# A change to a kernel

A Trainium2 kernel in raw Bass for eight cores. Each change is traced through the code before it is run; then its result is given, and at the end why.

## The inputs

The reference program's inputs, by name, type and shape, before any split over the cores:

~~~text
x: float32 [64, 128, 128]
adj: float32 [128, 128]
L0_gnn_Wg0: float32 [128, 128]
L0_gnn_bg0: float32 [128]
L0_gnn_Wg1: float32 [128, 128]
L0_gnn_bg1: float32 [128]
L0_gnn_Wih: float32 [4, 512, 128]
L0_gnn_Whh: float32 [4, 512, 128]
L0_gnn_bih: float32 [4, 512]
L0_gnn_bhh: float32 [4, 512]
L1_gnn_W1: float32 [128, 128]
L1_gnn_b1: float32 [128]
L1_gnn_W2: float32 [128, 128]
L1_gnn_b2: float32 [128]
L2_gnn_W: float32 [3, 128, 128]
L2_gnn_bias: float32 [128]
L3_gnn_Wqkv: float32 [128, 384]
L3_gnn_Wo: float32 [128, 128]
~~~

## The kernel

This version passes the check below. Parts that the changes do not touch are left out, as marked.

~~~python
from contextlib import ExitStack
import concourse.bass as bass
from concourse import mybir
F32 = mybir.dt.float32
ALU = mybir.AluOpType
ACT = mybir.ActivationFunctionType
AX = mybir.AxisListType
CORES = 8
N = 128
GB = 4
LANES = 2
GW = GB * N
SKIPS = 4
PTS = 8
H = N // 2
SEG = 16
BLOCK = 8
REFINE = 2
LN_EPS = 1e-5
NEG = -1e30
TINY = 1e-30
SPLIT = 1e-10
ZERO = 1e-8
LEAST = 1e-17
NONE = 1e-31
RESCALE = 4
SUMS_ON_VECTOR = N // 2
E2_MIN = 1e-14
CLUSTER = 0.25
GUARD = 1e-24
CLIP = 1e15
REC_MAX = 1e7
CUT = N // 8
EPS_LAPACK = 2.0 ** -24
NSTEP = N - 2
WIDTH = 4.0
FIRST_STEP = WIDTH / (N * PTS)
def build(nc, x, adj, Wg0, bg0, Wg1, bg1, Wih, Whh, bih, bhh, W1, b1, W2, b2, W3, b3, Wqkv, Wo, out):
    B = x.shape[0]
    assert B == LANES * GB
    T = B * N
    with ExitStack() as ctx:
        sbuf = lambda name, shape: ctx.enter_context(nc.sbuf_tensor(name, shape, F32))
        sem = lambda name: ctx.enter_context(nc.semaphore(name))
        bank = [ctx.enter_context(nc.psum_tensor(f"bank{i}", [128, 512], F32)) for i in range(8)]
        ident, ones, below, beside = (sbuf(n, [N, N]) for n in ("ident", "ones", "below", "beside"))
        iota_f, from_end = sbuf("iota_f", [N, N]), sbuf("from_end", [N, N])
        half_ident, off_diag = sbuf("half_ident", [N, N]), sbuf("off_diag", [N, N])
# ... lines 49 to 53 left out
        chosen = ctx.enter_context(nc.sbuf_tensor("chosen", [N, 8], mybir.dt.uint32))
        lap, deg_row, hs = sbuf("lap", [N, N]), sbuf("deg_row", [N, N]), sbuf("hs", [N, 8])
        BQ = sbuf("BQ", [N, 2, N])
# ... lines 57 to 66 left out
        QT = sbuf("QT", [N, N])
# ... lines 68 to 75 left out
        PAIRS = SEG // 2
# ... lines 77 to 82 left out
        QFB = sbuf("QFB", [N, 2, N])
        RFB = sbuf("RFB", [N, 2, N])
        gam, onehot, dxs = sbuf("gam", [N, N]), sbuf("onehot", [N, N]), sbuf("dxs", [N, N])
        zdn, zup, zt = sbuf("zdn", [N, N]), sbuf("zup", [N, N]), sbuf("zt", [N, N])
        AU, E, rec = sbuf("AU", [N, N]), sbuf("E", [N, N]), sbuf("rec", [N, N])
        es, sg = sbuf("es", [N, 64]), sbuf("sg", [N, 64])
        VT, U, UT = sbuf("VT", [N, N]), sbuf("U", [N, N]), sbuf("UT", [N, N])
# ... lines 90 to 97 left out
        NPG = 4 * SKIPS
# ... lines 99 to 112 left out
        G = matrices[:, 0:H // 2 * 8 * PTS].rearrange("p (j r c d f) -> p j r c d f", r=2, c=2, d=2, f=PTS)
        G2 = matrices[:, 0:4 * N].rearrange("p (j r c d) -> p j r c d", r=2, c=2, d=2)
        BLOCKS, ROWS = N // BLOCK, BLOCK + 4
# ... lines 116 to 125 left out
        e_vec, e_ten, e_pool = sem("e_vec"), sem("e_ten"), sem("e_pool")
# ... lines 127 to 134 left out
        NA = ("agg", "lin", "lin1", "mix")
# ... lines 136 to 142 left out
        lam_in, lam_out, vec_signed, vt_ready, eig_done = (sem(n) for n in
            ("lam_in", "lam_out", "vec_signed", "vt_ready", "eig_done"))
        vec_ready, rf_in, rf_AU, rf_S, rf_C, rf_UE, rf_EU, rf_chain = (sem(n) for n in
            ("vec_ready", "rf_in", "rf_AU", "rf_S", "rf_C", "rf_UE", "rf_EU", "rf_chain"))
        rf_gamma, basis_done, basis_copied, basis_squared = (sem(n) for n in
            ("rf_gamma", "basis_done", "basis_copied", "basis_squared"))
        NB = ("back", "agg", "lin", "lout", "spec", "split0", "split1", "split2", "mixs", "xT", "qk", "val", "score",
# ... lines 150 to 153 left out
        LN = [{n: sem(f"ln{i}_{n}") for n in ("in", "stat", "aggr", "ve", "rstd", "shift", "out")} for i in range(4)]
        first_out, out_stored = sem("first_out"), sem("out_stored")
        FUNC = {0: ACT.Sigmoid, 1: ACT.Sigmoid, 2: ACT.Tanh, 3: ACT.Sigmoid}
        ORDER = {3: (0, 2, 3), 4: (0, 2, 1, 3)}
        lanes = range(LANES)
        FIRST, SECOND = range(GB // 2), range(GB // 2, GB)
# ... lines 160 to 165 left out
        FILL_FROM, PIECES = 4, {"agg": GB, "lin": 2 * GB, "lin1": 2 * GB, "mix": GB}
# ... lines 167 to 171 left out
        WEIGHTS_FROM, PER_WEIGHT = at + 4, 3
        SETUPS = 3
# ... lines 174 to 181 left out
        CMP_BEFORE = 4
        def windows(p, L, s):
            v4 = hid[:, :].rearrange("p (b t) -> p b t", t=N)[:, L * GB:(L + 1) * GB, 0:N // p * p]
            return v4.rearrange("p b (w q) -> p b w q", q=p)[:, :, :, s]
# ... lines 186 to 213 left out
        def _(act):
            act.wait_ge(rows_done, 1)
            act.activation(rows_row[:, :], bank[6][0:1, 0:N], ACT.Copy).then_inc(rows_read, 1)
            def take_up(name, L):
                k, func = {"agg": (0, ACT.Copy), "lin": (1, ACT.Relu), "lin1": (0, ACT.Copy), "mix": (1, ACT.Relu)}[name]
                src = bank_conv(L, k)[:, :]
                dst = {"agg": aggA[L][:, :], "lin": linA[L], "lin1": lin1A[L], "mix": hid[:, L * GW:(L + 1) * GW]}[name]
                act.wait_ge(pA[name], L + 1)
                act.activation(dst, by_graph(src) if name.startswith("lin") else src, func).then_inc(rA[name], 1)
            def take_weight(i):
                if i < 8:
# ... lines 225 to 255 left out
            act.wait_ge(qt_done, 1)
            act.activation(QT[:, :], bank[7][:, N:2 * N], ACT.Copy).then_inc(qt_read, 1)
            act.wait_ge(levels_set, 1)
            act.activation(G[:, PAIRS:H // 2, 0, 0, :, :], spread_n(slice(PAIRS, H // 2)), ACT.Copy).then_inc(levels_spread, 1)
            def tanh(q, p, w, L):
                act.wait_ge(c_done, LANES * q + L + 1)
                act.activation(tanhc[L][:, 0:w], cell[L][:, 0:w], ACT.Tanh).then_inc(tanh_done, 1)
# ... lines 263 to 277 left out
            def first_norm(L):
                act.wait_ge(LN[0]["shift"], L + 1)
                for b in range(GB):
                    ins = act.activation(X1[L][:, b, :], bank1(L, 0)[:, b * N:(b + 1) * N], ACT.Identity,
                                         bias=shift[L][:, b:b + 1], scale=rstd[0][L][:, b:b + 1])
                ins.then_inc(LN[0]["out"], 1)
            first_norm(0)
            act.wait_ge(basis_done, 1)
            act.activation(zt[:, :], bank[1][:, 0:N], ACT.Copy).then_inc(basis_copied, 1)
            act.wait_ge(basis_copied, 1)
            act.activation(onehot[:, :], zt[:, :], ACT.Square).then_inc(basis_squared, 1)
            first_norm(1)
            def evac(src_bank, name, dst, k, L, func=ACT.Copy, **kw):
                act.wait_ge(pB[name], L + 1)
                act.activation(dst[L], by_graph(src_bank(L, k)[:, :]), func, **kw).then_inc(rB[name], 1)
            def exponentials(L):
                for b in range(GB):
                    if b in (FIRST[0], SECOND[0]):
                        act.wait_ge(sm_max, 2 * L + b // len(FIRST) + 1)
                    ins = act.activation(SC[L][:, b, :], SC[L][:, b, :], ACT.Exp, bias=smax[L][:, b:b + 1],
                                         accum_out=ssum[L][:, b:b + 1])
                ins.then_inc(sm_exp, 1)
# ... lines 300 to 325 left out
        def _(pool):
# ... lines 327 to 353 left out
            pool.wait_ge(e_pool, 3)
            pool.tensor_tensor(adj3T[:, 2 * N:3 * N], adjT[:, :], adj3T[:, 0:N], ALU.subtract).then_inc(e_pool, 1)
            pool.wait_ge(e_pool, 4)
            pool.tensor_tensor(adj3T[:, 2 * N:3 * N], adj3T[:, 2 * N:3 * N], adj3T[:, N:2 * N], ALU.subtract)\
# ... lines 358 to 363 left out
            def root(i, L):
                pool.wait_ge(LN[i]["ve"], L + 1)
                pool.tensor_tensor(rstd[i][L][:, :], ve[i][L][:, :], nhalf[:, 0:GB], ALU.pow).then_inc(LN[i]["rstd"], 1)
# ... lines 367 to 385 left out
        def _(pe):
            pe.wait_ge(const_ready, 6)
            pe.wait_ge(ld_adj, 16)
            pe.transpose(bank[0][:, 0:N], adj_sb[:, :], ident[:, :]).then_inc(e_ten, 1)
            pe.wait_ge(e_vec, 9)
            pe.matmul(bank[1][:, 0:N], ones[:, :], deg_row[:, :], start=True, stop=True).then_inc(e_ten, 1)
            pe.wait_ge(e_vec, 11)
            pe.transpose(bank[0][:, 0:N], lap[:, :], ident[:, :]).then_inc(e_ten, 1)
            pe.matmul(bank[6][0:1, 0:N], ones[:, 0:1], adjT[:, :], start=True, stop=True).then_inc(rows_done, 1)
            pe.wait_ge(e_vec, 14)
            pe.matmul(bank[7][:, 0:N], BQ[:, 0, 0:1].broadcast_to([N, N]), ident[:, :], start=True, stop=True)\
                .then_inc(e_ten, 1)
            pe.wait_ge(rows_read, 1)
            def convolutions():
# ... lines 400 to 436 left out
            def weights(i):
# ... lines 438 to 453 left out
                elif i == 9:
                    pe.wait_ge(wt_read, 6)
                    pe.matmul(bank_conv(0, 1)[:, 0:NPG], b_nat[:, 0, :], ident[0:NPG, 0:NPG], start=True, stop=False)
                    pe.matmul(bank_conv(0, 1)[:, 0:NPG], b_nat[:, 1, :], ident[0:NPG, 0:NPG], start=False, stop=True)\
                        .then_inc(setup_done, 1)
                else:
                    pe.wait_ge(wt_read, 8)
                    pe.wait_ge(setup_read, 1)
# ... lines 462 to 465 left out
            for k in range(NSTEP):
                q = k + 1
                z = 2 if k % RESCALE == RESCALE - 1 else 1
                pe.wait_ge(w_ready, k + 1)
                pe.matmul(bank_y[k % 2][:, q:N], prod[:, z:z + 1].broadcast_to([N, N]), BQ[:, 0, q:N], start=True, stop=True)\
                    .then_inc(y_done, 1)
                if k >= FILL_FROM:
                    next(conv, None)
                if k + 1 in weight_at:
                    weights(weight_at[k + 1])
# ... lines 476 to 481 left out
            for q, (p, s, nw, ng, n0) in enumerate(stages):
                w = GB * nw
                if q == CMP_BEFORE:
                    pe.wait_ge(cmp_ready, 1)
                    pe.matmul(bank[3][:, 0:N], ones[:, :], gam[:, :], start=True, stop=True).then_inc(cmp_summed, 1)
                    pe.wait_ge(cmp_ready, 2)
                    pe.matmul(bank[3][:, N:N + 1], gam[:, :], ones[:, 0:1], start=True, stop=True)
                    pe.matmul(bank[3][:, N + 1:N + 1 + PTS], onehot[:, :], cnt[:, :], start=True, stop=True)\
                        .then_inc(cmp_summed, 1)
# ... lines 491 to 505 left out
                            pe.matmul(out_k[k], WhhT[:, 4 * (p - 1) + gate, :], hprev[L][:, 0:w],
                                      start=False, stop=True).then_inc(gate_done, 1)
            pe.wait_ge(gate_read, gates_before)
            for L in lanes:
                pe.wait_ge(hid_copied, L + 1)
                for b in range(GB):
                    o = bank1(L, 0)[:, b * N:(b + 1) * N]
                    pe.matmul(o, HS[L][:, b, :], ident[:, :], start=True, stop=False)
                    mm = pe.matmul(o, ident[:, :], xs[L][:, b, :], start=False, stop=True)
                mm.then_inc(pB["back"], 1)
            def keep_clock(times, spare=1):
                for _ in range(times):
                    pe.matmul(bank[spare][:, 0:N], ident[:, :], ident[:, :], start=True, stop=True)
            pe.wait_ge(vec_ready, 1)
            pe.transpose(bank[3][:, 0:N], zt[:, :], ident[:, :]).then_inc(e_ten, 1)
            pe.wait_ge(lam_in, 1)
            pe.matmul(bank[7][:, 0:N], ones[:, :], deg_row[:, :], start=True, stop=True).then_inc(lam_out, 1)
            pe.wait_ge(vt_ready, 1)
            pe.matmul(bank[4][:, 0:N], QT[:, :], VT[:, :], start=True, stop=True).then_inc(e_ten, 1)
            pe.matmul(bank[5][:, 0:N], VT[:, :], QT[:, :], start=True, stop=True).then_inc(e_ten, 1)
            for r in range(REFINE):
                last = r == REFINE - 1
                pe.wait_ge(rf_in, 3 * r + 1)
                pe.matmul(bank[4][:, 0:N], lap[:, :], U[:, :], start=True, stop=True).then_inc(rf_AU, 1)
                pe.matmul(bank[3][:, 0:N], U[:, :], U[:, :], start=True, stop=True).then_inc(rf_S, 1)
                if last:
                    pe.matmul(bank[1][:, 0:N], U[:, :], BQ[:, 1, :], start=True, stop=True).then_inc(basis_done, 1)
                pe.wait_ge(rf_in, 3 * r + 2)
                pe.matmul(bank[5][:, 0:N], U[:, :], AU[:, :], start=True, stop=True).then_inc(rf_C, 1)
                pe.wait_ge(rf_gamma, r + 1)
                if not last:
                    pe.matmul(bank[4][:, 0:N], UT[:, :], gam[:, :], start=True, stop=False)
                pe.matmul(bank[6][:, 0:N], gam[:, :], UT[:, :], start=True, stop=False)
                pe.wait_ge(rf_in, 3 * r + 3)
                if not last:
                    pe.matmul(bank[4][:, 0:N], UT[:, :], E[:, :], start=False, stop=True).then_inc(rf_UE, 1)
                pe.matmul(bank[6][:, 0:N], E[:, :], UT[:, :], start=False, stop=True).then_inc(rf_EU, 1)
            keep_clock(4, 3)
            pe.wait_ge(vec_signed, 1)
            pe.transpose(bank[4][:, 0:N], UT[:, :], ident[:, :]).then_inc(e_ten, 1)
            pe.wait_ge(eig_done, 1)
            pe.wait_ge(e_pool, 6)
            def each(banks, name, k, L, lhsT, rhs, waits):
                for s in waits:
                    pe.wait_ge(s, L + 1)
                for b in range(GB):
                    o = banks(L, k)[:, b * N:(b + 1) * N]
                    if rhs is None:
                        mm = pe.transpose(o, lhsT[L][:, b, :], ident[:, :])
                    else:
                        mm = pe.matmul(o, lhsT[L][:, b, :], rhs(b), start=True, stop=True)
                mm.then_inc(pB[name], 1)
            def whole(banks, name, k, L, lhsT, src, waits):
                for s in waits:
                    pe.wait_ge(s, L + 1)
                pe.matmul(banks(L, k)[:, :], lhsT, flat(src[L]), start=True, stop=True).then_inc(pB[name], 1)
            adj_k = lambda k: (lambda b: adj3T[:, k * N:(k + 1) * N])
            def split(k, L):
                banks, place = ((bank2, 0), (bank2, 1), (bank1, 1))[k]
                each(banks, f"split{k}", place, L, X3, adj_k(k), [LN[1]["out"]])
            def mix_split(L):
                for k in range(3):
                    pe.wait_ge(rB[f"split{k}"], L + 1)
                for b in range(GB):
                    for k, Y in enumerate((Y0, Y1, Y2)):
                        mm = pe.matmul(bank2(L, 1)[:, b * N:(b + 1) * N], Y[L][:, b, :], W3_sb[:, k, :],
                                       start=k == 0, stop=k == 2)
                mm.then_inc(pB["mixs"], 1)
# ... lines 574 to 579 left out
            for L in lanes:
                whole(bank1, "spec", 0, L, UT[:, :], P2, [rB["lout"]])
            keep_clock(16)
            for k in range(3):
                split(k, 0)
# ... lines 585 to 589 left out
            def query_key(L):
                whole(bank2, "qk", 1, L, Wqk[:, :], XT, [rB["xT"]])
            def value(L):
                each(bank2, "val", 0, L, XT, lambda b: Wvo[:, :], [])
            def score(L):
                each(bank2, "score", 1, L, XM, lambda b: XT[L][:, b, :], [rB["qk"]])
            def attend_T(L):
                each(bank2, "attT", 0, L, SC, None, [sm_exp, rB["val"]])
            def attend(L):
                each(bank2, "att", 1, L, Y0, lambda b: VV[L][:, b, :], [rB["attT"]])
            each(bank2, "xT", 0, 0, X2, None, [LN[2]["out"]])
            query_key(0)
            value(0)
            score(0)
            each(bank2, "xT", 0, 1, X2, None, [LN[2]["out"]])
            query_key(1)
            value(1)
            attend_T(0)
            score(1)
            attend(0)
            keep_clock(8)
            attend_T(1)
            keep_clock(3)
            attend(1)
        @block.vector
        def _(v):
            n = [0]
            def step(ins):
                n[0] += 1
                ins.then_inc(e_vec, 1)
                v.wait_ge(e_vec, n[0])
# ... lines 621 to 623 left out
            step(v.scalar_tensor_tensor(lap[:, :], adj_sb[:, :], 1.0, ident[:, :], ALU.mult, ALU.mult,
                                        accum_out=hs[:, 2:3]))
            v.wait_ge(e_ten, 1)
            step(v.tensor_reduce(hs[:, 1:2], bank[0][:, 0:N], AX.X, ALU.add))
            step(v.scalar_tensor_tensor(hs[:, 5:6], hs[:, 0:1], hs[:, 1:2], hs[:, 2:3], ALU.add, ALU.subtract))
            step(v.tensor_scalar(hs[:, 3:4], hs[:, 5:6], TINY, None, ALU.max))
            step(v.tensor_copy(adjT[:, :], bank[0][:, 0:N]))
            step(v.scalar_tensor_tensor(lap[:, :], ident[:, :], hs[:, 5:6], adj_sb[:, :], ALU.mult, ALU.subtract))
            v.wait_ge(e_pool, 1)
            step(v.scalar_tensor_tensor(hs[:, 6:7], hs[:, 5:6], 0.0, hs[:, 4:5], ALU.is_gt, ALU.mult))
            step(v.tensor_scalar(deg_row[:, :], ident[:, :], hs[:, 6:7], None, ALU.mult))
            step(v.tensor_scalar(lap[:, :], lap[:, :], hs[:, 6:7], None, ALU.mult))
            v.wait_ge(e_ten, 2)
            step(v.tensor_tensor(lap[:, :], lap[:, :], bank[1][:, 0:N], ALU.mult))
            Bm, Q = BQ[:, 0, :], BQ[:, 1, :]
            step(v.tensor_copy(Q, ident[:, :]))
            v.wait_ge(e_ten, 3)
            step(v.tensor_tensor(lap[:, :], lap[:, :], bank[0][:, 0:N], ALU.add))
            step(v.scalar_tensor_tensor(Bm, lap[:, :], 0.5, beside[:, :], ALU.mult, ALU.add))
            step(v.tensor_scalar(lap[:, :], lap[:, :], 0.5, None, ALU.mult))
            v.memset(E_rep[:, N - 1:N], 0.0)
            for P in (polys, poly1):
# ... lines 646 to 650 left out
            v.memset(inv_gam[:, 0:1], 1.0)
            v.wait_ge(e_ten, 4)
            v.tensor_copy(xrow[0][:, :], bank[7][:, 0:N]).then_inc(x_ready, 1)
            own_count = 0
            def own(ins):
                nonlocal own_count
                own_count += 1
                ins.then_inc(hh_own, 1)
                return own_count
            def update_Q(x_q, k):
                v.wait_ge(upd_ready, k + 1)
                return own(v.scalar_tensor_tensor(Q[:, k + 1:N], x_q, upd[:, 1:2], Q[:, k + 1:N], ALU.mult, ALU.add))
            def update_B(x_q, k):
                v.scalar_tensor_tensor(Bm[:, k + 1:N], x_q, upd[:, 0:1], Bm[:, k + 1:N], ALU.mult, ALU.add)\
                    .then_inc(B_updated, 1)
            for k in range(NSTEP):
# ... lines 667 to 700 left out
                at_bv = own(v.scalar_tensor_tensor(minus_bv, norm2[:, :], half_turned, sumsq[:, :], ALU.mult, ALU.subtract))
                v.wait_ge(hh_own, at_signs)
                ins = v.scalar_tensor_tensor(beta, flipped, -0.5, norm2[:, :], ALU.add, ALU.mult)
                beta_made = (beta_set, k // RESCALE + 1) if rescale else (hh_own, own_count + 1)
# ... lines 705 to 755 left out
            v.tensor_scalar(level_n[:, 0, 1:N], NE2[:, 0:N - 1], E2_MIN, -1.0, ALU.max, ALU.mult)
            v.tensor_scalar(level_n[:, 1, :], NE2[:, ::-1], E2_MIN, -1.0, ALU.max, ALU.mult).then_inc(levels_set, 1)
            v.memset(es[:, 2:3], FIRST_STEP)
            step(v.tensor_scalar(es[:, 3:4], iota_p[:, :], WIDTH / N, es[:, 0:1], ALU.mult, ALU.add))
# ... lines 760 to 793 left out
                def __init__(self, sem):
                    self.sem, self.c = sem, 0
                def __call__(self, ins):
                    self.c += 1
                    ins.then_inc(self.sem, 1)
                    v.wait_ge(self.sem, self.c)
                def mark(self, ins):
                    self.c += 1
                    ins.then_inc(self.sem, 1)
                    return self.c
                def need(self, mark):
                    v.wait_ge(self.sem, mark)
                def end(self):
                    v.sem_clear(range(self.sem.num, self.sem.num + 1))
            def sweep(lstm_slots):
# ... lines 809 to 828 left out
                SEGS = H // SEG
                def neighbours(s_, half):
                    levels = slice(SEG // 2 * half, SEG // 2 * (half + 1))
                    lower, upper = (polys[:, s_, 1 + i + levels.start:1 + i + levels.stop, :] for i in range(2))
                    return v.tensor_tensor(cmpb[:, :, :].rearrange("p (s t d) f -> p s t (d f)", t=SEG, d=2)[:, s_, levels, :],
                                           lower, upper, ALU.mult)
                for i in range(5):
                    build(0, i)
                for s_ in range(SEGS):
                    P = polys[:, s_, :, :]
# ... lines 839 to 903 left out
            link.end()
            v.tensor_scalar(gam[:, :], iota_f[:, :], cnt[:, 0:1], None, ALU.is_ge).then_inc(cmp_ready, 1)
            next(lstm)
            next(lstm)
# ... lines 908 to 919 left out
            EARLY, LATE = (4, 5, 6, 7), (11, 12, 13, 14)
# ... lines 921 to 966 left out
            SEGMENTS = N // SEG
            UPPER, LOWER = (1, SEG // 2 + 2), (SEG // 2 + 2, SEG + 2)
            def guarded(s_):
                return link.mark(v.tensor_scalar(rpoly1[:, s_, 1:SEG + 2, :], poly1[:, s_, 1:SEG + 2, :], GUARD, None, ALU.add))
            def inverted(s_, levels):
                rp = rpoly1[:, s_, levels[0]:levels[1], :]
                return link.mark(v.reciprocal(rp, rp))
            def ratios(d, forth, segs):
                out = (QFB if forth else RFB)[:, d, ::1 if d == 0 else -1].rearrange("p (s t) -> p s t", t=SEG)[:, segs, :]
                here, following = slice(1, SEG + 1), slice(2, SEG + 2)
                over, under = (following, here) if forth else (here, following)
                return link.mark(v.tensor_tensor(out, poly1[:, segs, over, d], rpoly1[:, segs, under, d], ALU.mult))
            HALF = slice(0, SEGMENTS // 2)
            for s_ in range(SEGMENTS):
                P, start, half = poly1[:, s_, :, :], poly1[:, s_, 0:2, :], poly1[:, s_, BLOCK:BLOCK + 2, :]
                def block_terms(i):
                    return link.mark(v.tensor_tensor(
                        terms8[:, :, :, :], G8[:, 2 * s_ + i, 0:BLOCK, :, :],
                        P[:, BLOCK * i:BLOCK * i + 2, :].unsqueeze(1).broadcast_to([N, BLOCK, 2, 2]), ALU.mult))
                def block_state(i):
                    return link.mark(v.tensor_tensor(P[:, BLOCK * i + 2:BLOCK * i + BLOCK + 2, :], terms8[:, :, 0, :],
                                                     terms8[:, :, 1, :], ALU.add))
# ... lines 989 to 1003 left out
                link.need(at_state)
                at_mags = link.mark(v.scalar_tensor_tensor(mags[:, :, 0:2], half, -1.0, half, ALU.mult, ALU.max))
                at_terms = block_terms(1)
                link.need(at_mags)
                at_mag = link.mark(v.scalar_tensor_tensor(mags[:, 0, 0:2], mags[:, 0, 0:2], TINY, mags[:, 1, 0:2],
                                                          ALU.max, ALU.max))
                if s_ >= SEGMENTS - 2:
                    ratios(s_ % 2, False, HALF)
                link.need(at_terms)
                at_state = block_state(1)
                if s_ < SEGMENTS - 1:
                    link.need(at_mag)
                    at_scale = link.mark(v.reciprocal(scl[:, 0:2], mags[:, 0, 0:2]))
                if s_ > 0:
                    at_lower = inverted(s_ - 1, LOWER)
            REST = slice(SEGMENTS // 2, SEGMENTS)
# ... lines 1020 to 1025 left out
            link.need(at_forth)
            at_less = link.mark(v.tensor_tensor(gam[:, :], QFB[:, 1, :], dxs[:, :], ALU.subtract))
            ratios(0, False, REST)
            link.need(at_less)
            link(v.tensor_tensor(gam[:, :], gam[:, :], QFB[:, 0, :], ALU.add))
            at_sizes = link.mark(v.scalar_tensor_tensor(zt[:, :], gam[:, :], -1.0, gam[:, :], ALU.mult, ALU.max))
            at_clipped = link.mark(v.tensor_scalar(RFB[:, :, :], RFB[:, :, :], CLIP, -CLIP, ALU.min, ALU.max))
            link.need(at_sizes)
            at_least = link.mark(v.tensor_reduce(es[:, 8:9], zt[:, :], AX.X, ALU.min))
            link.need(at_clipped)
            v.scalar_tensor_tensor(AU[:, 1:N], RFB[:, 1, 1:N], -1.0, E_rep[:, 0:N - 1], ALU.mult, ALU.mult)
            link.need(at_least)
            at_smallest = link.mark(v.scalar_tensor_tensor(zt[:, :], zt[:, :], es[:, 8:9], from_end[:, :], ALU.is_le, ALU.mult))
            v.scalar_tensor_tensor(E[:, 0:N - 1], RFB[:, 0, 0:N - 1], -1.0, E_rep[:, 0:N - 1], ALU.mult, ALU.mult)
            link.need(at_smallest)
            link(v.tensor_reduce(es[:, 9:10], zt[:, :], AX.X, ALU.max))
            link(v.tensor_scalar(onehot[:, :], from_end[:, :], es[:, 9:10], None, ALU.is_equal))
            link.mark(v.tensor_tensor_scan(zdn[:, 1:N], AU[:, 1:N], onehot[:, 1:N], onehot[:, 0:1], ALU.mult, ALU.add))
            link.mark(v.tensor_tensor_scan(zup[:, N - 2::-1], E[:, N - 2::-1], onehot[:, N - 2::-1],
                                                   onehot[:, N - 1:N], ALU.mult, ALU.add))
            v.tensor_copy(zdn[:, 0:1], onehot[:, 0:1])
            at_ends = link.mark(v.tensor_copy(zup[:, N - 1:N], onehot[:, N - 1:N]))
            v.scalar_tensor_tensor(from_end[:, :], gam[:, :], 1.0, onehot[:, :], ALU.mult, ALU.mult, accum_out=es[:, 12:13])
            link.need(at_ends)
            link(v.tensor_tensor(zdn[:, :], zdn[:, :], onehot[:, :], ALU.subtract))
            link(v.tensor_tensor(zt[:, :], zdn[:, :], zup[:, :], ALU.add))
            v.scalar_tensor_tensor(gam[:, :], zt[:, :], 1.0, zt[:, :], ALU.mult, ALU.mult,
                                   accum_out=es[:, 10:11]).then_inc(z2_done, 1)
            def norm_stats(i, src, L, graphs=range(GB)):
                v.wait_ge(LN[i]["in"], L + 1)
                for b in graphs:
                    ins = v.bn_stats(stats[L][:, b, :], src[L][:, b, :])
                if GB - 1 in graphs:
                    ins.then_inc(LN[i]["stat"], 1)
            def first_stats(L, graphs):
                v.wait_ge(pB["back"], L + 1)
                for b in graphs:
                    ins = v.bn_stats(stats[L][:, b, :], bank1(L, 0)[:, b * N:(b + 1) * N])
                if GB - 1 in graphs:
                    ins.then_inc(LN[0]["stat"], 1)
            def norm_shift(i, L):
                v.wait_ge(LN[i]["rstd"], L + 1)
                v.scalar_tensor_tensor(shift[L][:, :], mv[i][L][:, :, 0], -1.0, rstd[i][L][:, :], ALU.mult, ALU.mult)\
                    .then_inc(LN[i]["shift"], 1)
            def norm_aggr(i, L):
                v.wait_ge(LN[i]["stat"], L + 1)
                for b in range(GB):
                    ins = v.bn_aggr(mv[i][L][:, b, :], stats[L][:, b, :])
                ins.then_inc(LN[i]["aggr"], 1)
            def norm_eps(i, L):
                v.wait_ge(LN[i]["aggr"], L + 1)
                v.tensor_scalar(ve[i][L][:, :], mv[i][L][:, :, 1], LN_EPS, None, ALU.add).then_inc(LN[i]["ve"], 1)
            def norm_scale(i, src, dst, L, graphs=range(GB)):
                v.wait_ge(LN[i]["rstd"], L + 1)
                for b in graphs:
                    ins = v.tensor_scalar(dst[L][:, b, :], src[L][:, b, :], mv[i][L][:, b, 0:1],
                                          rstd[i][L][:, b:b + 1], ALU.subtract, ALU.mult)
                if GB - 1 in graphs:
                    ins.then_inc(LN[i]["out"], 1)
            lam_row = bank[7][:, 0:N]
            couplings = E_rep[:, CUT - 1:N - 1:CUT]
            sgn_E, sums, half_sgn_v, quarters, halves, torn, least_torn, sign = (
                sg[:, i:j] for i, j in ((0, 7), (7, 14), (14, 21), (21, 25), (25, 27), (27, 30), (30, 31), (31, 32)))
            right_quarter, right_half, cut_holds = (chosen[:, i:j] for i, j in ((0, 2), (2, 3), (3, 6)))
            link = Link(rf_chain)
            v.wait_ge(z2_done, 1)
            link.mark(v.reciprocal(es[:, 13:14], es[:, 10:11]))
            at_sign_E = link.mark(v.tensor_scalar(sgn_E, couplings, 0.0, 2.0, ALU.is_ge, ALU.mult))
            first_stats(0, range(1))
            link.need(at_sign_E - 1)
            at_shift = link.mark(v.tensor_tensor(es[:, 13:14], es[:, 13:14], es[:, 12:13], ALU.mult))
            link.need(at_sign_E)
            at_sign_E = link.mark(v.tensor_scalar(sgn_E, sgn_E, -1.0, None, ALU.add))
            link.need(at_shift)
            at_shift = link.mark(v.tensor_scalar(es[:, 13:14], es[:, 13:14], es[:, 2:3], es[:, 18:19], ALU.min, ALU.max))
            v.wait_ge(root_done, 1)
            v.tensor_scalar(zt[:, :], zt[:, :], es[:, 11:12], None, ALU.mult).then_inc(vec_ready, 1)
            link.need(at_shift)
            link(v.tensor_tensor(es[:, 5:6], es[:, 13:14], es[:, 5:6], ALU.add))
            v.tensor_scalar(deg_row[:, :], ident[:, :], es[:, 5:6], es[:, 14:15], ALU.mult, ALU.mult).then_inc(lam_in, 1)
            at_lam = link.mark(v.tensor_tensor(es[:, 16:17], es[:, 5:6], es[:, 14:15], ALU.mult))
            v.wait_ge(e_ten, 5)
            v.tensor_copy(VT[:, :], bank[3][:, 0:N]).then_inc(vt_ready, 1)
            first_stats(0, range(1, GB))
            link.need(at_lam)
            v.wait_ge(lam_out, 1)
            at_differences = link.mark(v.tensor_scalar(rec[:, :], lam_row, es[:, 16:17], GUARD, ALU.subtract, ALU.add))
            at_least = link.mark(v.tensor_scalar(least_torn, lam_row[:, N - 1:N], 8 * EPS_LAPACK / 2 ** 0.5, es[:, 15:16],
                                                 ALU.mult, ALU.mult))
            v.wait_ge(e_ten, 6)
            v.tensor_copy(U[:, :], bank[4][:, 0:N]).then_inc(rf_in, 1)
            norm_aggr(0, 0)
            for r in range(REFINE):
                v.wait_ge(rf_in, 3 * r + 1)
                at_Ulam = link.mark(v.tensor_tensor(zdn[:, :], U[:, :], lam_row, ALU.mult))
                if r == 0:
                    link.need(at_differences)
                    link.mark(v.reciprocal(rec[:, 0:H], rec[:, 0:H]))
                    v.wait_ge(e_ten, 7)
                    at_UT = link.mark(v.tensor_copy(UT[:, :], bank[5][:, 0:N]))
                else:
                    v.wait_ge(rf_EU, r)
                    at_UT = link.mark(v.tensor_tensor(UT[:, :], UT[:, :], bank[6][:, 0:N], ALU.add))
                    first_stats(1, SECOND)
                v.wait_ge(rf_AU, r + 1)
                link.need(at_Ulam)
                v.tensor_tensor(AU[:, :], bank[4][:, 0:N], zdn[:, :], ALU.subtract).then_inc(rf_in, 1)
                if r == 0:
                    norm_eps(0, 0)
                    at_rec = link.mark(v.reciprocal(rec[:, H:N], rec[:, H:N]))
                v.wait_ge(rf_S, r + 1)
                v.scalar_tensor_tensor(gam[:, :], bank[3][:, 0:N], -0.5, half_ident[:, :], ALU.mult, ALU.add)\
                    .then_inc(rf_gamma, 1)
                if r == 0:
                    link.need(at_rec)
                    at_rec = link.mark(v.tensor_scalar(rec[:, :], rec[:, :], REC_MAX, -REC_MAX, ALU.min, ALU.max))
                    link.need(at_rec)
                else:
                    norm_aggr(0, 1)
                    norm_eps(0, 1)
                    v.wait_ge(basis_copied, 1)
                    at_sums = link.mark(v.tensor_tensor(sums, zt[:, CUT:N:CUT], sgn_E, ALU.mult))
                    link.need(at_sums)
                    at_sums = link.mark(v.tensor_tensor(sums, sums, zt[:, CUT - 1:N - 1:CUT], ALU.add))
                v.wait_ge(rf_C, r + 1)
                at_E = link.mark(v.tensor_tensor(E[:, :], bank[5][:, 0:N], rec[:, :], ALU.mult))
                if r > 0:
                    link.need(at_sums)
                    at_torn = link.mark(v.tensor_tensor(torn, sums[:, 1:6:2], couplings[:, 1:6:2], ALU.mult))
                link.need(at_E)
                at_square = link.mark(v.tensor_tensor(zup[:, :], E[:, :], E[:, :], ALU.mult))
                v.wait_ge(rf_gamma, r + 1)
                at_E = link.mark(v.tensor_tensor(E[:, :], E[:, :], gam[:, :], ALU.subtract))
                link.need(at_square)
                at_near = link.mark(v.scalar_tensor_tensor(zup[:, :], zup[:, :], CLUSTER ** 2, off_diag[:, :], ALU.is_le,
                                                           ALU.mult))
                if r > 0:
                    link.need(at_torn)
                    at_torn = link.mark(v.tensor_tensor(torn, torn, torn, ALU.mult))
                link.need(at_E)
                link.need(at_near)
                v.tensor_tensor(E[:, :], E[:, :], zup[:, :], ALU.mult).then_inc(rf_in, 1)
                if r == 0:
                    link.need(at_least)
                    at_least = link.mark(v.tensor_tensor(least_torn, least_torn, least_torn, ALU.mult))
                    norm_shift(0, 0)
                    first_stats(1, FIRST)
                    v.wait_ge(rf_UE, r + 1)
                    v.tensor_tensor(U[:, :], U[:, :], bank[4][:, 0:N], ALU.add).then_inc(rf_in, 1)
            v.wait_ge(basis_squared, 1)
            at_quarters = link.mark(v.tensor_reduce(quarters, onehot[:, :].rearrange("p (q i) -> p q i", q=4), AX.X, ALU.add))
            at_signs = link.mark(v.tensor_scalar(half_sgn_v, sums, 0.0, 0.5, ALU.is_ge, ALU.subtract))
            link.need(at_torn)
            link.need(at_least)
            at_holds = link.mark(v.tensor_tensor(cut_holds, torn, least_torn.broadcast_to([N, 3]), ALU.is_gt))
            link.need(at_quarters)
            at_right = link.mark(v.tensor_tensor(right_quarter, quarters[:, 1::2], quarters[:, 0::2], ALU.is_gt))
            at_halves = link.mark(v.tensor_tensor(halves, quarters[:, 0::2], quarters[:, 1::2], ALU.add))
            link.need(at_signs)
            link.need(at_right)
            at_first = link.mark(v.copy_predicated(half_sgn_v[:, 0::4], right_quarter, half_sgn_v[:, 2::4]))
            link.need(at_halves)
            at_right = link.mark(v.tensor_tensor(right_half, halves[:, 1:2], halves[:, 0:1], ALU.is_gt))
            link.need(at_holds)
            link.need(at_first)
            link(v.copy_predicated(half_sgn_v[:, 0::4], cut_holds[:, 0::2], half_sgn_v[:, 1::4]))
            link.need(at_right)
            link(v.copy_predicated(half_sgn_v[:, 0:1], right_half, half_sgn_v[:, 4:5]))
            link(v.copy_predicated(half_sgn_v[:, 0:1], cut_holds[:, 1:2], half_sgn_v[:, 3:4]))
            at_sign = link.mark(v.tensor_scalar(sign, half_sgn_v[:, 0:1], -2.0, None, ALU.mult))
            link.need(at_UT)
            link.need(at_sign)
            at_signed = link.mark(v.tensor_scalar(zdn[:, :], UT[:, :], sign, None, ALU.mult))
            norm_shift(0, 1)
            v.wait_ge(rf_EU, REFINE)
            link.need(at_signed)
            v.scalar_tensor_tensor(UT[:, :], bank[6][:, 0:N], sign, zdn[:, :], ALU.mult, ALU.add).then_inc(vec_signed, 1)
            v.wait_ge(e_ten, 8)
            v.tensor_copy(U[:, :], bank[4][:, 0:N]).then_inc(eig_done, 1)
            v.wait_ge(eig_done, 1)
            v.wait_ge(ld_w, 16 * 8)
            link(v.tensor_reduce(es[:, 59:60], U[:, :], AX.X, ALU.add))
            v.tensor_scalar(U_b2[:, :], b2_rep[:, :], es[:, 59:60], None, ALU.mult).then_inc(eig_done, 1)
            def add_up(name, i, banks, k, src, dst, bias, L):
                v.wait_ge(pB[name], L + 1)
                v.wait_ge(bias, L + 1)
                v.tensor_tensor(dst[L], by_graph(banks(L, k)[:, :]), src[L], ALU.add).then_inc(LN[i]["in"], 1)
                norm_stats(i, dst, L)
            def spread(i, L):
                norm_aggr(i, L)
                norm_eps(i, L)
            add_up("spec", 1, bank1, 0, X1, X1, bias2_added, 0)
            spread(1, 0)
# ... lines 1219 to 1226 left out
            for L in lanes:
# ... lines 1228 to 1231 left out
                v.wait_ge(pB["score"], L + 1)
                halves_of = lambda a: [a[:, g[0]:g[-1] + 1] for g in (FIRST, SECOND)]
                for h, (scores, masked, least) in enumerate(zip(*map(halves_of, (by_graph(bank2(L, 1)[:, :]), SC[L],
                                                                                 smax[L])))):
                    v.scalar_tensor_tensor(masked, scores, N ** -0.5, mask[:, :].unsqueeze(1).broadcast_to([N, GB // 2, N]),
                                           ALU.mult, ALU.add).then_inc(sm_in, 1)
                    v.wait_ge(sm_in, 2 * L + h + 1)
                    v.tensor_reduce(least, masked, AX.X, ALU.max, negate=True).then_inc(sm_max, 1)
            def weigh(L):
                v.wait_ge(sm_exp, L + 1)
                v.reciprocal(srec[L][:, :], ssum[L][:, :]).then_inc(sm_rec, 1)
            def attended(L):
                v.wait_ge(sm_rec, L + 1)
                v.wait_ge(pB["att"], L + 1)
                for b in range(GB):
                    ins = v.scalar_tensor_tensor(X2[L][:, b, :], bank2(L, 1)[:, b * N:(b + 1) * N],
                                                 srec[L][:, b:b + 1], X2[L][:, b, :], ALU.mult, ALU.add)
                ins.then_inc(LN[3]["in"], 1)
            def last_shift(L):
                v.wait_ge(LN[3]["rstd"], L + 1)
                v.scalar_tensor_tensor(shift[L][:, :], mv[3][L][:, :, 0], -1.0, rstd[3][L][:, :], ALU.mult, ALU.mult)\
                    .then_inc(LN[3]["shift"], 1)
# ... lines 1254 to 1261 left out
            spread(3, 1)
            norm_scale(3, X2, OUTB, 0, SECOND)
            last_shift(1)
            norm_scale(3, X2, OUTB, 1, SECOND)
SPLIT_INPUT = "x"
INPUTS = ("x", "adj", "L0_gnn_Wg0", "L0_gnn_bg0", "L0_gnn_Wg1", "L0_gnn_bg1", "L0_gnn_Wih", "L0_gnn_Whh", "L0_gnn_bih",
          "L0_gnn_bhh", "L1_gnn_W1", "L1_gnn_b1", "L1_gnn_W2", "L1_gnn_b2", "L2_gnn_W", "L2_gnn_bias", "L3_gnn_Wqkv",
          "L3_gnn_Wo")
def kernel(**inputs):
# ... lines 1271 to 1277 left out
    for name in INPUTS:
        whole = np.ascontiguousarray(inputs[name])
        parts = [whole[c * graphs:(c + 1) * graphs] if name == SPLIT_INPUT else whole for c in range(CORES)]
        for in_map, part in zip(in_maps, parts):
            in_map[f"in_{name}"] = np.ascontiguousarray(part)
        args.append(nc.dram_tensor(f"in_{name}", parts[0].shape, mybir.dt.from_np(whole.dtype), kind="ExternalInput").ap())
    args.append(nc.dram_tensor("out", (graphs, N, N), F32, kind="ExternalOutput").ap())
# ... lines 1285 to 1288 left out
~~~

## The check

Each version is built for the chip and then run in the instruction-level simulator with its race detector on. The run must end, and the outputs must be finite and agree with the reference within bounds. A version can fail by a data race, a semaphore race, a deadlock, NaN or inf, wrong values, a read of memory that it has not written, or a refusal by the build. The simulator fills memory that was never written with NaN and refuses most reads of bytes that still belong to an earlier tile.

## Change 1, to the kernel above

~~~diff
--- before.py
+++ after.py
@@ -518,20 +518,23 @@
                     pe.matmul(bank[spare][:, 0:N], ident[:, :], ident[:, :], start=True, stop=True)
             pe.wait_ge(vec_ready, 1)
             pe.transpose(bank[3][:, 0:N], zt[:, :], ident[:, :]).then_inc(e_ten, 1)
+            pe.wait_ge(vt_ready, 1)
+            pe.matmul(bank[4][:, 0:N], QT[:, :], VT[:, :], start=True, stop=True).then_inc(e_ten, 1)
             pe.wait_ge(lam_in, 1)
             pe.matmul(bank[7][:, 0:N], ones[:, :], deg_row[:, :], start=True, stop=True).then_inc(lam_out, 1)
-            pe.wait_ge(vt_ready, 1)
-            pe.matmul(bank[4][:, 0:N], QT[:, :], VT[:, :], start=True, stop=True).then_inc(e_ten, 1)
             pe.matmul(bank[5][:, 0:N], VT[:, :], QT[:, :], start=True, stop=True).then_inc(e_ten, 1)
             for r in range(REFINE):
                 last = r == REFINE - 1
                 pe.wait_ge(rf_in, 3 * r + 1)
                 pe.matmul(bank[4][:, 0:N], lap[:, :], U[:, :], start=True, stop=True).then_inc(rf_AU, 1)
-                pe.matmul(bank[3][:, 0:N], U[:, :], U[:, :], start=True, stop=True).then_inc(rf_S, 1)
                 if last:
                     pe.matmul(bank[1][:, 0:N], U[:, :], BQ[:, 1, :], start=True, stop=True).then_inc(basis_done, 1)
+                else:
+                    pe.matmul(bank[3][:, 0:N], U[:, :], U[:, :], start=True, stop=True).then_inc(rf_S, 1)
                 pe.wait_ge(rf_in, 3 * r + 2)
                 pe.matmul(bank[5][:, 0:N], U[:, :], AU[:, :], start=True, stop=True).then_inc(rf_C, 1)
+                if last:
+                    pe.matmul(bank[3][:, 0:N], U[:, :], U[:, :], start=True, stop=True).then_inc(rf_S, 1)
                 pe.wait_ge(rf_gamma, r + 1)
                 if not last:
                     pe.matmul(bank[4][:, 0:N], UT[:, :], gam[:, :], start=True, stop=False)
@@ -540,9 +543,10 @@
                 if not last:
                     pe.matmul(bank[4][:, 0:N], UT[:, :], E[:, :], start=False, stop=True).then_inc(rf_UE, 1)
                 pe.matmul(bank[6][:, 0:N], E[:, :], UT[:, :], start=False, stop=True).then_inc(rf_EU, 1)
-            keep_clock(4, 3)
+            keep_clock(8, 3)
             pe.wait_ge(vec_signed, 1)
             pe.transpose(bank[4][:, 0:N], UT[:, :], ident[:, :]).then_inc(e_ten, 1)
+            keep_clock(3, 3)
             pe.wait_ge(eig_done, 1)
             pe.wait_ge(e_pool, 6)
             def each(banks, name, k, L, lhsT, rhs, waits):
@@ -1084,8 +1088,8 @@
                     ins.then_inc(LN[i]["out"], 1)
             lam_row = bank[7][:, 0:N]
             couplings = E_rep[:, CUT - 1:N - 1:CUT]
-            sgn_E, sums, half_sgn_v, quarters, halves, torn, least_torn, sign = (
-                sg[:, i:j] for i, j in ((0, 7), (7, 14), (14, 21), (21, 25), (25, 27), (27, 30), (30, 31), (31, 32)))
+            sgn_E, sums, signs, quarters, halves, torn, least_torn = (
+                sg[:, i:j] for i, j in ((0, 7), (7, 14), (14, 21), (21, 25), (25, 27), (27, 30), (30, 31)))
             right_quarter, right_half, cut_holds = (chosen[:, i:j] for i, j in ((0, 2), (2, 3), (3, 6)))
             link = Link(rf_chain)
             v.wait_ge(z2_done, 1)
@@ -1115,91 +1119,87 @@
             v.wait_ge(e_ten, 6)
             v.tensor_copy(U[:, :], bank[4][:, 0:N]).then_inc(rf_in, 1)
             norm_aggr(0, 0)
-            for r in range(REFINE):
-                v.wait_ge(rf_in, 3 * r + 1)
-                at_Ulam = link.mark(v.tensor_tensor(zdn[:, :], U[:, :], lam_row, ALU.mult))
-                if r == 0:
-                    link.need(at_differences)
-                    link.mark(v.reciprocal(rec[:, 0:H], rec[:, 0:H]))
-                    v.wait_ge(e_ten, 7)
-                    at_UT = link.mark(v.tensor_copy(UT[:, :], bank[5][:, 0:N]))
-                else:
-                    v.wait_ge(rf_EU, r)
-                    at_UT = link.mark(v.tensor_tensor(UT[:, :], UT[:, :], bank[6][:, 0:N], ALU.add))
-                    first_stats(1, SECOND)
-                v.wait_ge(rf_AU, r + 1)
-                link.need(at_Ulam)
-                v.tensor_tensor(AU[:, :], bank[4][:, 0:N], zdn[:, :], ALU.subtract).then_inc(rf_in, 1)
-                if r == 0:
-                    norm_eps(0, 0)
-                    at_rec = link.mark(v.reciprocal(rec[:, H:N], rec[:, H:N]))
-                v.wait_ge(rf_S, r + 1)
-                v.scalar_tensor_tensor(gam[:, :], bank[3][:, 0:N], -0.5, half_ident[:, :], ALU.mult, ALU.add)\
-                    .then_inc(rf_gamma, 1)
-                if r == 0:
-                    link.need(at_rec)
-                    at_rec = link.mark(v.tensor_scalar(rec[:, :], rec[:, :], REC_MAX, -REC_MAX, ALU.min, ALU.max))
-                    link.need(at_rec)
-                else:
-                    norm_aggr(0, 1)
-                    norm_eps(0, 1)
-                    v.wait_ge(basis_copied, 1)
-                    at_sums = link.mark(v.tensor_tensor(sums, zt[:, CUT:N:CUT], sgn_E, ALU.mult))
-                    link.need(at_sums)
-                    at_sums = link.mark(v.tensor_tensor(sums, sums, zt[:, CUT - 1:N - 1:CUT], ALU.add))
-                v.wait_ge(rf_C, r + 1)
-                at_E = link.mark(v.tensor_tensor(E[:, :], bank[5][:, 0:N], rec[:, :], ALU.mult))
-                if r > 0:
-                    link.need(at_sums)
-                    at_torn = link.mark(v.tensor_tensor(torn, sums[:, 1:6:2], couplings[:, 1:6:2], ALU.mult))
-                link.need(at_E)
-                at_square = link.mark(v.tensor_tensor(zup[:, :], E[:, :], E[:, :], ALU.mult))
-                v.wait_ge(rf_gamma, r + 1)
-                at_E = link.mark(v.tensor_tensor(E[:, :], E[:, :], gam[:, :], ALU.subtract))
-                link.need(at_square)
-                at_near = link.mark(v.scalar_tensor_tensor(zup[:, :], zup[:, :], CLUSTER ** 2, off_diag[:, :], ALU.is_le,
-                                                           ALU.mult))
-                if r > 0:
-                    link.need(at_torn)
-                    at_torn = link.mark(v.tensor_tensor(torn, torn, torn, ALU.mult))
-                link.need(at_E)
-                link.need(at_near)
-                v.tensor_tensor(E[:, :], E[:, :], zup[:, :], ALU.mult).then_inc(rf_in, 1)
-                if r == 0:
-                    link.need(at_least)
-                    at_least = link.mark(v.tensor_tensor(least_torn, least_torn, least_torn, ALU.mult))
-                    norm_shift(0, 0)
-                    first_stats(1, FIRST)
-                    v.wait_ge(rf_UE, r + 1)
-                    v.tensor_tensor(U[:, :], U[:, :], bank[4][:, 0:N], ALU.add).then_inc(rf_in, 1)
+            v.wait_ge(rf_in, 1)
+            at_Ulam = link.mark(v.tensor_tensor(zdn[:, :], U[:, :], lam_row, ALU.mult))
+            link.need(at_differences)
+            link.mark(v.reciprocal(rec[:, 0:H], rec[:, 0:H]))
+            v.wait_ge(rf_AU, 1)
+            link.need(at_Ulam)
+            v.tensor_tensor(AU[:, :], bank[4][:, 0:N], zdn[:, :], ALU.subtract).then_inc(rf_in, 1)
+            v.wait_ge(e_ten, 7)
+            at_UT = link.mark(v.tensor_copy(UT[:, :], bank[5][:, 0:N]))
+            norm_eps(0, 0)
+            at_rec = link.mark(v.reciprocal(rec[:, H:N], rec[:, H:N]))
+            v.wait_ge(rf_S, 1)
+            link.need(at_UT)
+            v.scalar_tensor_tensor(gam[:, :], bank[3][:, 0:N], -0.5, half_ident[:, :], ALU.mult, ALU.add).then_inc(rf_gamma, 1)
+            link.need(at_rec)
+            at_rec = link.mark(v.tensor_scalar(rec[:, :], rec[:, :], REC_MAX, -REC_MAX, ALU.min, ALU.max))
+            v.wait_ge(rf_C, 1)
+            link.need(at_rec)
+            link(v.tensor_tensor(E[:, :], bank[5][:, 0:N], rec[:, :], ALU.mult))
+            at_square = link.mark(v.tensor_tensor(zup[:, :], E[:, :], E[:, :], ALU.mult))
+            v.wait_ge(rf_gamma, 1)
+            link.mark(v.tensor_tensor(E[:, :], E[:, :], gam[:, :], ALU.subtract))
+            link.need(at_square)
+            at_near = link.mark(v.scalar_tensor_tensor(zup[:, :], zup[:, :], CLUSTER ** 2, off_diag[:, :], ALU.is_le, ALU.mult))
+            at_least = link.mark(v.tensor_tensor(least_torn, least_torn, least_torn, ALU.mult))
+            link.need(at_near)
+            v.tensor_tensor(E[:, :], E[:, :], zup[:, :], ALU.mult).then_inc(rf_in, 1)
+            norm_shift(0, 0)
+            first_stats(1, FIRST)
+            v.wait_ge(rf_UE, 1)
+            v.tensor_tensor(U[:, :], U[:, :], bank[4][:, 0:N], ALU.add).then_inc(rf_in, 1)
+            v.wait_ge(rf_in, 4)
+            at_Ulam = link.mark(v.tensor_tensor(zdn[:, :], U[:, :], lam_row, ALU.mult))
+            v.wait_ge(rf_EU, 1)
+            at_UT = link.mark(v.tensor_tensor(UT[:, :], UT[:, :], bank[6][:, 0:N], ALU.add))
+            first_stats(1, SECOND)
+            v.wait_ge(rf_AU, 2)
+            link.need(at_Ulam)
+            v.tensor_tensor(AU[:, :], bank[4][:, 0:N], zdn[:, :], ALU.subtract).then_inc(rf_in, 1)
+            norm_aggr(0, 1)
+            norm_eps(0, 1)
+            v.wait_ge(basis_copied, 1)
+            link(v.tensor_tensor(sums, zt[:, CUT:N:CUT], sgn_E, ALU.mult))
+            at_sums = link.mark(v.tensor_tensor(sums, sums, zt[:, CUT - 1:N - 1:CUT], ALU.add))
+            v.wait_ge(rf_S, 2)
+            link.need(at_UT)
+            v.scalar_tensor_tensor(gam[:, :], bank[3][:, 0:N], -0.5, half_ident[:, :], ALU.mult, ALU.add).then_inc(rf_gamma, 1)
+            v.wait_ge(rf_C, 2)
+            at_E = link.mark(v.tensor_tensor(E[:, :], bank[5][:, 0:N], rec[:, :], ALU.mult))
+            link.need(at_sums)
+            link.mark(v.tensor_tensor(torn, sums[:, 1:6:2], couplings[:, 1:6:2], ALU.mult))
+            at_signs = link.mark(v.tensor_scalar(signs, sums, 0.0, 0.5, ALU.is_ge, ALU.subtract))
+            link.need(at_E)
+            at_square = link.mark(v.tensor_tensor(zup[:, :], E[:, :], E[:, :], ALU.mult))
+            v.wait_ge(rf_gamma, 2)
+            link.mark(v.tensor_tensor(E[:, :], E[:, :], gam[:, :], ALU.subtract))
+            link.need(at_square)
+            at_near = link.mark(v.scalar_tensor_tensor(zup[:, :], zup[:, :], CLUSTER ** 2, off_diag[:, :], ALU.is_le, ALU.mult))
             v.wait_ge(basis_squared, 1)
             at_quarters = link.mark(v.tensor_reduce(quarters, onehot[:, :].rearrange("p (q i) -> p q i", q=4), AX.X, ALU.add))
-            at_signs = link.mark(v.tensor_scalar(half_sgn_v, sums, 0.0, 0.5, ALU.is_ge, ALU.subtract))
+            link.need(at_near)
+            v.tensor_tensor(E[:, :], E[:, :], zup[:, :], ALU.mult).then_inc(rf_in, 1)
+            at_torn = link.mark(v.tensor_tensor(torn, torn, torn, ALU.mult))
+            link.need(at_quarters)
+            at_signs = link.mark(v.tensor_scalar(signs, signs, -2.0, None, ALU.mult))
+            link.mark(v.tensor_tensor(right_quarter, quarters[:, 1::2], quarters[:, 0::2], ALU.is_gt))
+            at_halves = link.mark(v.tensor_tensor(halves, quarters[:, 0::2], quarters[:, 1::2], ALU.add))
             link.need(at_torn)
-            link.need(at_least)
             at_holds = link.mark(v.tensor_tensor(cut_holds, torn, least_torn.broadcast_to([N, 3]), ALU.is_gt))
-            link.need(at_quarters)
-            at_right = link.mark(v.tensor_tensor(right_quarter, quarters[:, 1::2], quarters[:, 0::2], ALU.is_gt))
-            at_halves = link.mark(v.tensor_tensor(halves, quarters[:, 0::2], quarters[:, 1::2], ALU.add))
-            link.need(at_signs)
+            link.need(at_halves)
+            at_first = link.mark(v.copy_predicated(signs[:, 0::4], right_quarter, signs[:, 2::4]))
+            at_right = link.mark(v.tensor_tensor(right_half, halves[:, 1:2], halves[:, 0:1], ALU.is_gt))
             link.need(at_right)
-            at_first = link.mark(v.copy_predicated(half_sgn_v[:, 0::4], right_quarter, half_sgn_v[:, 2::4]))
-            link.need(at_halves)
-            at_right = link.mark(v.tensor_tensor(right_half, halves[:, 1:2], halves[:, 0:1], ALU.is_gt))
-            link.need(at_holds)
-            link.need(at_first)
-            link(v.copy_predicated(half_sgn_v[:, 0::4], cut_holds[:, 0::2], half_sgn_v[:, 1::4]))
-            link.need(at_right)
-            link(v.copy_predicated(half_sgn_v[:, 0:1], right_half, half_sgn_v[:, 4:5]))
-            link(v.copy_predicated(half_sgn_v[:, 0:1], cut_holds[:, 1:2], half_sgn_v[:, 3:4]))
-            at_sign = link.mark(v.tensor_scalar(sign, half_sgn_v[:, 0:1], -2.0, None, ALU.mult))
-            link.need(at_UT)
-            link.need(at_sign)
-            at_signed = link.mark(v.tensor_scalar(zdn[:, :], UT[:, :], sign, None, ALU.mult))
+            link(v.copy_predicated(signs[:, 0::4], cut_holds[:, 0::2], signs[:, 1::4]))
+            at_side = link.mark(v.copy_predicated(signs[:, 0:1], right_half, signs[:, 4:5]))
             norm_shift(0, 1)
-            v.wait_ge(rf_EU, REFINE)
-            link.need(at_signed)
-            v.scalar_tensor_tensor(UT[:, :], bank[6][:, 0:N], sign, zdn[:, :], ALU.mult, ALU.add).then_inc(vec_signed, 1)
+            v.wait_ge(rf_EU, 2)
+            v.tensor_tensor(UT[:, :], UT[:, :], bank[6][:, 0:N], ALU.add)
+            link.need(at_side)
+            link(v.copy_predicated(signs[:, 0:1], cut_holds[:, 1:2], signs[:, 3:4]))
+            v.tensor_scalar(UT[:, :], UT[:, :], signs[:, 0:1], None, ALU.mult).then_inc(vec_signed, 1)
             v.wait_ge(e_ten, 8)
             v.tensor_copy(U[:, :], bank[4][:, 0:N]).then_inc(eig_done, 1)
             v.wait_ge(eig_done, 1)
~~~

### Trace

1. Hunks in the diff's order.
 - PE, before the refinement: the bank 4 product (`e_ten` 6) now precedes the `lam_in` wait and the bank 7 product.
 - PE loop: with `last`, the bank 3 product (`rf_S`) moves behind the bank 5 product (`rf_C`).
 - PE tail: `keep_clock(8, 3)` replaces 4, and a new `keep_clock(3, 3)` sits between the transpose into bank 4 and the `eig_done` wait.
 - Vector names: `half_sgn_v` becomes `signs` at sg 14:21, and `sign` at 31:32 goes.
 - Vector refinement: the loop is written out twice. Operations on `UT`, `AU`, `gam`, `E`, `zup` and `torn` change order, and the sign is applied to `UT` in place.

2. Does the new PE order deadlock? PE issues the transpose (`e_ten` 5), waits `vt_ready` 1, does bank 4 (`e_ten` 6), waits `lam_in` 1, does bank 7 (`lam_out` 1), then bank 5 (`e_ten` 7). Vector writes `deg_row` with `lam_in` before it waits `e_ten` 5 and copies `VT` with `vt_ready`. Only then does it wait `lam_out` 1 and `e_ten` 6. Every increment PE waits for comes before Vector's dependent waits, so there is no cycle. `deg_row` and `VT` are each read behind their own semaphore.

3. `rf_in` by hand. The copy to `U` gives 1, the first `AU` 2, the first `E` product 3, the updated `U` 4, the second `AU` 5, the second `E` product 6. PE waits 1, 2, 3 for r = 0 and 4, 5, 6 for r = 1. The values still match their meanings.

4. Does `rf_S` 2 after `rf_C` 2 block anything? With r = 1, PE waits `rf_in` 4, does bank 4 and bank 1 (`basis_done`), waits `rf_in` 5, then does bank 5 and bank 3. Vector gives `rf_in` 5 before `v.wait_ge(basis_copied, 1)` and before `v.wait_ge(rf_S, 2)`. ACT reaches `basis_done` after `first_norm(0)`, whose `shift` comes from `norm_shift(0, 0)` in the first trip. The bank 3 write follows PE's `rf_gamma` 1 wait, which is raised by the instruction that read bank 3. This closes.

5. Bank 5 in the first trip. Which accesses touch it?
 - PE writes it with `pe.matmul(bank[5][:, 0:N], VT[:, :], QT[:, :], ...)`, giving `e_ten` 7.
 - Vector reads it with `at_UT = link.mark(v.tensor_copy(UT[:, :], bank[5][:, 0:N]))`.
 - PE writes it again with `pe.matmul(bank[5][:, 0:N], U[:, :], AU[:, :], ...).then_inc(rf_C, 1)`.
 - Vector reads that second product into `E`.
 Before the change, the copy to `UT` was issued before `v.tensor_tensor(AU...).then_inc(rf_in, 1)`. PE's `rf_in` 2 wait therefore stood behind the first read. Afterwards Vector's order is `wait_ge(rf_AU, 1)`, `need(at_Ulam)`, AU with `rf_in` 2, `wait_ge(e_ten, 7)`, copy of bank 5 to `UT`.

6. Does another wait keep the second bank 5 write behind that copy? Between `e_ten` 7 and the write, PE passes `rf_in` 1 (raised by the `U` copy) and `rf_in` 2 (raised by `AU`). Both increments belong to Vector instructions ahead of the `UT` copy. `link.need(at_UT)` stands before `gam`, which raises `rf_gamma` 1, and PE waits for `rf_gamma` 1 only after the bank 5 write. `at_UT` counts on `rf_chain`, for which no PE line here waits. Nothing orders the copy's read before PE's write.

7. Is the overlap real in time? `e_ten` 7 was raised before PE entered the loop, so that wait holds Vector hardly at all. When `AU` completes, PE is released to write bank 5 and Vector goes on to read all 128 columns of it on all 128 partitions. The Trainium skill's PSUM page states that a TensorE write and a VectorE read on one bank and quadrant at the same time raise a collision, and that the hardware does not arbitrate. The two accesses even share the same bytes: `UT` may take part of U^T·AU in place of the transposed eigenvectors. This is an unordered write after read.

8. Other first-trip orders. `gam` is written after `need(at_UT)`, so PE's reads of `UT` behind `rf_gamma` 1 see the copy. `link.need(at_rec)` precedes the product of bank 5 and `rec`. The `E` subtraction is issued before `at_near`, and `need(at_near)` waits for a later Vector instruction. VectorE is strict FIFO, and the passing text leans on the same fact with its unmarked `AU[:, 1:N]` product, followed by marked ones. The `E` product is covered.

9. Second trip. `UT` is rewritten behind `rf_EU` 1, which also covers PE's reads of `gam` and `E` from trip one. `gam` again follows `need(at_UT)`. `signs` reads `sums` after `need(at_sums)`. The scaling by -2.0 follows `need(at_quarters)`, a later instruction than the making of `signs`. `torn` is squared after its product, with `at_near` in between.

10. Sign choice. `signs[:, 0::4]` is columns 0 and 4, `2::4` is 2 and 6, `1::4` is 1 and 5, so the widths of two match `right_quarter` and `cut_holds[:, 0::2]`. Scaling every candidate by -2 before the selection yields the same ±1 as scaling the selected one. The three later selections are each separated by `link(...)` or `need(at_side)`. The last `UT` add waits `rf_EU` 2, and the blocking `link(v.copy_predicated(...))` behind it stands between the add and the in-place multiply. This closes.

11. `keep_clock` writes bank 3. Vector's last read of bank 3 is `gam` with `rf_gamma` 2, which PE has waited for. The second call runs beside Vector's read of bank 4, a different bank. This closes.

12. Weighing. The counts, the sign selection and the moved `rf_S` hold up. The moved `UT` copy does not: its read of bank 5 and PE's `rf_C` product have no ordering between them on any schedule, and they are due at nearly the same moment. Wrong values would only be a consequence. The expected first failure is a data race on bank 5 in the first refinement trip.

Verdict before the run: it fails with a data race (chance of passing: 3 in 100).

### Result

The version failed with a data race.

~~~text
PsumBankConflict: PSUM bank conflict (core 0): PE WRITE(bank5) and the earlier DVE READ(bank5) both use PSUM bank 5, partitions 0-31, and nothing orders them: the earlier instruction is DVE instruction #2632 and engine PE is only synchronized with DVE instructions through #2631.
Prior Instruction I-7204 : DVE TensorCopy wait:S[e_ten]>=7 out=[dt.float32@UT_set:[[128, 128], [1, 128]]] in=[dt.float32@bank5_set:[[512, 128], [1, 128]]]  update:S[rf_chain]++1
Current Instruction I-1985 :  PE Matmult wait:S[rf_in]>=2 out=[dt.float32@bank5_set:[[512, 128], [1, 128]]] in=[dt.float32@AU_set:[[128, 128], [1, 128]], dt.float32@U_set:[[128, 128], [1, 128]]] start_tensor_calc=True stop_tensor_calc=True tile_size=(128, 128) tile_position=(0, 0)  update:S[rf_C]++1
~~~

## Trying a fix

Steps 5 to 7 found this: DVE #2632 is the `e_ten` 7 copy into `UT`, and PE's `rf_C` product waits `rf_in` 2, raised by #2631, the `AU` subtraction. The repair puts the copy before that increment. Only this reordered line pair is at fault; the rest stays.

~~~diff
--- before.py
+++ after.py
@@ -1124,9 +1124,9 @@
             link.need(at_differences)
             link.mark(v.reciprocal(rec[:, 0:H], rec[:, 0:H]))
+            v.wait_ge(e_ten, 7)
+            at_UT = link.mark(v.tensor_copy(UT[:, :], bank[5][:, 0:N]))
             v.wait_ge(rf_AU, 1)
             link.need(at_Ulam)
             v.tensor_tensor(AU[:, :], bank[4][:, 0:N], zdn[:, :], ALU.subtract).then_inc(rf_in, 1)
-            v.wait_ge(e_ten, 7)
-            at_UT = link.mark(v.tensor_copy(UT[:, :], bank[5][:, 0:N]))
             norm_eps(0, 0)
             at_rec = link.mark(v.reciprocal(rec[:, H:N], rec[:, H:N]))
~~~

The copy of bank 5 now stands ahead of the `AU` subtraction on Vector, so PE's wait for `rf_in` 2 covers its read, as in the passing kernel. PE raises `e_ten` 7 without waiting for `AU`, so no cycle arises. No increment is added or lost, and `need(at_UT)` still names the copy's count. The remaining risk is a second fault in the rewritten second trip or sign selection, whose orders all appear covered. Chance of passing: 90 in 100.

The patched version passed the check.

The run confirms that, with the copy ahead of `AU`, the whole changed version passes in the simulator; the patched version was not run on a chip. The patch cures the fault and gives up one part of the change, `AU` issued ahead of the copy. A new semaphore, raised by the copy and awaited by PE before its `rf_C` product, would be another place to mend. No hunk was tested alone.

## Why change 1 failed

The rule is that two engines' accesses to one PSUM bank and the same partitions need an ordering; the message states it. PE's wait covers only the Vector instructions up to the one that gives the awaited count, not those issued after it. In the passing kernel the copy to `UT` stood ahead of the `AU` subtraction, so the count that released PE also stood behind the bank 5 read.

The Trainium skill's PSUM page says a TensorE write and a VectorE read together on one bank and quadrant raise an error and can return wrong data, so a chip is exposed too; no chip run is shown.

The trace in hindsight. The forecast of the trace was right. Steps 5 and 6 decided it, and they hold: the message confirms both instructions and the missing order. The patched version keeps the new PE order, the late second `rf_S`, the in-place sign and the extra `keep_clock` calls, so its pass bears out, for the simulator, what steps 2, 4, 9, 10 and 11 conclude. The trace named no second fault, and the patched run showed none.

To carry over. When a Vector read of a PSUM bank is moved past the instruction whose increment releases PE, check that PE's next write to that bank is still ordered behind the read, by a count that the read or something ordered after it gives.
